# A change to a kernel

A Trainium2 kernel in Tile for eight cores. Each change is traced through the code before it is run; then its result is given, and at the end why.

## The inputs

From the reference program:

~~~python
kernel_name = 'mk_adaln_attn_ffn_d1_seqx_r8_5ad9c4'
~~~

The reference program's inputs, by name, type and shape, before any split over the cores:

~~~text
x: bfloat16 [128, 32, 256]
cond_2048: bfloat16 [128, 256]
L0_cond_rms_weight: bfloat16 [256]
L0_cond_Wk: bfloat16 [256, 256]
L0_cond_Wo: bfloat16 [256, 256]
L0_cond_ln_gamma: bfloat16 [256]
L0_cond_ln_beta: bfloat16 [256]
L0_attn_W_attn: bfloat16 [256, 768]
L0_attn_b_attn: bfloat16 [768]
L0_attn_W_proj: bfloat16 [256, 256]
L0_attn_b_proj: bfloat16 [256]
L0_cond2_W_ih: bfloat16 [256, 768]
L0_cond2_W_hh: bfloat16 [256, 768]
L0_cond2_b_ih: bfloat16 [768]
L0_cond2_b_hh: bfloat16 [768]
L0_ffn_weight: bfloat16 [256, 256]
L0_ffn_scale_weight: bfloat16 [256]
L0_ffn_bias: bfloat16 [256]
~~~

## The kernel

This version passes the check below.

~~~python
import numpy as np
import ml_dtypes
from concourse import bass, mybir
BF = mybir.dt.bfloat16
F32 = mybir.dt.float32
AF = mybir.ActivationFunctionType
OP = mybir.AluOpType
AX = mybir.AxisListType
ROUNDS = [(0, 16), (16, 16)]
CHUNKS = [(0, 8), (8, 8), (16, 8), (24, 4), (28, 1), (29, 2), (31, 1)]
def input_shard_spec():
    return {"x": (("core_a", "core_b", "hbm"), None, None)}
def _pack(d):
    off, arrs, o = {}, [], 0
    for k, a in d.items():
        a = np.asarray(a, dtype=np.float32)
        off[k] = (o, a.shape[1])
        arrs.append(a)
        o += a.shape[1]
    return off, np.concatenate(arrs, axis=1)
def _consts():
    p = np.arange(128)[:, None]
    c = np.arange(512)[None, :]
    c32, c128 = c[:, :32], c[:, :128]
    first = {"BS": (p // 4 == c32), "I128": (p == c128)}
    key, m = p % 32, 2.0 ** (-(8.0 / 32) * 1)
    val = np.where(key <= c32, (key - c32) * m, -30000.0).astype(np.float32)
    hi = val.astype(ml_dtypes.bfloat16).astype(np.float32)
    sel = np.zeros((128, 4))
    sel[0, 0] = sel[0, 2] = sel[1, 2] = sel[0, 3] = 1.0
    sel[1, 1] = sel[1, 3] = 0.5
    second = {
        "TM": (p // 8 == c // 32),
        "I32R": (p % 32 == c128 % 32),
        "I32X": (p % 32 == c // 16),
        "G4": (p // 32 == c128 // 32),
        "ONE32": (p // 32 == c32 // 8),
        "BB": np.where(p < 32, hi, np.where((p < 64) & (key <= c32), val - hi, 0.0)),
        "SEL": sel,
        "FQ": (p // 64 == c32 // 16) & (p % 16 == c32 % 16),
    }
    f = {
        "GM": (p // 8 == c128 // 8),
        "MS": (p % 8 == c[:, :8]),
        "MH": np.where((p // 8) % 4 == c[:, :4], 8.0 ** -0.5, 0.0),
        "MR": (p // 32 == c[:, :4]),
        "MJ": ((p // 16) % 4 == c[:, :4]),
        "EPS": np.full((128, 1), 1e-6),
    }
    (o1, a1), (o2, a2), (o3, a3) = _pack(first), _pack(second), _pack(f)
    return o1, a1.astype(ml_dtypes.bfloat16), o2, a2.astype(ml_dtypes.bfloat16), o3, a3
def kernel(tc, ins, outs):
    nc = tc.nc
    out = outs[0]
    x, cond = ins["x"], ins["cond_2048"]
    o1, a1, o2, a2, o3, a3 = _consts()
    c1_d = nc.inline_tensor(a1, name="c_first")
    c2_d = nc.inline_tensor(a2, name="c_second")
    cf_d = nc.inline_tensor(a3, name="c_f32")
    ET = mybir.EngineType
    with (
        tc.sbuf_pool(name="w", bufs=1) as W,
        tc.sbuf_pool(name="st", bufs=2) as ST,
        tc.psum_pool(name="ps", bufs=1) as PS,
        tc.manual_schedule(engines={ET.PE, ET.Activation, ET.DVE, ET.Pool}),
    ):
        def bank(i, shape=(128, 512), dt=F32):
            return PS.tile(list(shape), dt, tag="b%d" % i, name="b%d" % i)
        def mm(o, l, r, start, stop=True, tp=None):
            nc.tensor.matmul(o, l, r, start=start, stop=stop, skip_group_check=True, tile_position=tp)
        xt = W.tile([128, 4, 256], BF, name="xt")
        c1 = W.tile([128, a1.shape[1]], BF, name="c1")
        c2 = W.tile([128, a2.shape[1]], BF, name="c2")
        cf = W.tile([128, a3.shape[1]], F32, name="cf")
        wk = W.tile([128, 2, 256], BF, name="wk")
        wo = W.tile([128, 2, 256], BF, name="wo")
        watt = W.tile([128, 2, 768], BF, name="watt")
        wproj = W.tile([128, 2, 256], BF, name="wproj")
        wih = W.tile([128, 2, 768], BF, name="wih")
        whh = W.tile([128, 2, 768], BF, name="whh")
        wff = W.tile([128, 2, 256], BF, name="wff")
        wrow = W.tile([2, 128], BF, name="wrow")
        qrow = W.tile([2, 128], BF, name="qrow")
        vrow = W.tile([14, 128], BF, name="vrow")
        brow = W.tile([128, 768], BF, name="brow")
        frow = W.tile([128, 256], BF, name="frow")
        h0r = W.tile([16, 256], BF, name="h0r")
        def wview(n):
            return ins[n].rearrange("(k p) n -> p k n", p=128)
        def rows(n):
            return ins[n].rearrange("(n p) -> n p", p=128)
        def row(n):
            return ins[n].rearrange("(o n) -> o n", o=1)
        zt = W.tile([128, 512], BF, name="zt")
        nc.vector.memset(zt[:], 0.0)
        nc.sync.dma_start(out=xt[:], in_=x.rearrange("(g b) t e -> (b t) g e", g=4))
        nc.scalar.dma_start(out=c1[:], in_=c1_d[:, :])
        nc.sync.dma_start(out=wk[:], in_=wview("L0_cond_Wk"))
        nc.gpsimd.dma_start(out=wrow[:], in_=rows("L0_cond_rms_weight"))
        nc.gpsimd.dma_start(out=qrow[:], in_=cond[1:2, :].rearrange("o (n p) -> (o n) p", p=128))
        nc.sync.dma_start(out=cf[:], in_=cf_d[:, :])
        nc.scalar.preload_act_table_set("natural_log_exp_and_others")
        nc.sync.dma_start(out=wo[:], in_=wview("L0_cond_Wo"))
        nc.sync.dma_start(out=c2[:], in_=c2_d[:, :])
        nc.sync.dma_start(out=watt[:], in_=wview("L0_attn_W_attn"))
        for i, (n, k) in enumerate((("L0_cond_ln_gamma", 2), ("L0_cond_ln_beta", 2), ("L0_attn_b_attn", 6),
                                    ("L0_attn_b_proj", 2), ("L0_ffn_scale_weight", 2))):
            o = (0, 2, 4, 10, 12)[i]
            nc.gpsimd.dma_start(out=vrow[o:o + k, :], in_=rows(n))
        nc.vector.memset(brow[:, 0:384], 0.0)
        nc.vector.memset(brow[:, 384:768], 0.0)
        nc.vector.memset(frow[:], 0.0)
        RR = [W.tile([128, 32], F32, name="R%d" % i) for i in range(4)]
        for r in RR:
            nc.vector.memset(r[:], 0.0)
        nc.sync.dma_start(out=wproj[:], in_=wview("L0_attn_W_proj"))
        nc.sync.dma_start(out=wih[:], in_=wview("L0_cond2_W_ih"))
        nc.sync.dma_start(out=whh[:], in_=wview("L0_cond2_W_hh"))
        nc.gpsimd.dma_start(out=wff[:], in_=wview("L0_ffn_weight"))
        nc.sync.dma_start(out=brow[0:1, :], in_=row("L0_cond2_b_ih"))
        nc.sync.dma_start(out=brow[1:2, :], in_=row("L0_cond2_b_hh"))
        nc.sync.dma_start(out=frow[0:1, :], in_=row("L0_ffn_bias"))
        pid = nc.sync.partition_id()
        nc.sync.dma_start(out=h0r[:], in_=cond[bass.ds(pid * 16, 16), :])
        def C(k):
            src, (o, n) = (c1, o1[k]) if k in o1 else (c2, o2[k])
            return src[:, o:o + n]
        def Cf(k):
            o, n = o3[k]
            return cf[:, o:o + n]
        I128 = C("I128")
        wb = bank(3)
        def warm(n, cols=512):
            for _ in range(n):
                mm(wb[:, 0:cols], zt[:, 0:128], zt[:, 0:cols], start=True)
        whq = W.tile([128, 2, 768], BF, name="whq")
        whn = W.tile([128, 2, 768], BF, name="whn")
        wfs = W.tile([128, 2, 256], BF, name="wfs")
        for dst, gate, f in ((whq, 0, 0.25), (whq, 1, 0.5), (whq, 2, 0.125), (whn, 0, -0.5), (whn, 2, -0.25)):
            gs = slice(gate * 256, gate * 256 + 256)
            nc.gpsimd.tensor_scalar(dst[:, :, gs], whh[:, :, gs], f, 1.0, op0=OP.mult, op1=OP.mult)
        warm(99, 32)
        brp = [bank(kk) for kk in range(2)]
        for kk in range(2):
            for g in range(4):
                mm(brp[kk][:, g * 32: g * 32 + 32],
                   xt[:, g, kk * 128:(kk + 1) * 128], C("BS"), start=(g == 0))
        brT = W.tile([128, 2, 128], BF, name="brT")
        nc.vector.tensor_copy(brT[:, 0, :], brp[0][:, 0:128])
        nc.scalar.copy(brT[:, 1, :], brp[1][:, 0:128])
        wkT = W.tile([128, 2, 256], BF, name="wkT")
        woT = W.tile([128, 2, 256], BF, name="woT")
        def transpose_w(src, tags):
            tps = [bank(tag, (128, 1024), BF) for tag in tags]
            for hk in range(2):
                for ok in range(2):
                    nc.tensor.transpose(tps[hk][:, ok * 128: ok * 128 + 128],
                                        src[:, ok, hk * 128:(hk + 1) * 128], I128)
            return tps
        tpw = transpose_w(wk, (7, 6))
        nc.vector.tensor_copy(wkT[:, 0, :], tpw[0][:, 0:256])
        nc.scalar.copy(wkT[:, 1, :], tpw[1][:, 0:256])
        wqr = W.tile([2, 128], BF, name="wqr")
        nc.vector.tensor_mul(wqr[:], wrow[:], qrow[:])
        kp = bank(1)
        for kk in range(2):
            mm(kp[:, 0:256], brT[:, kk, :], wkT[:, kk, :], start=(kk == 0))
        sq = W.tile([128, 256], BF, name="sq")
        ssq = W.tile([128, 1], F32, name="ssq")
        nc.scalar.activation(sq[:], kp[:, 0:256], AF.Square, accum_out=ssq[:])
        wqp = bank(5, (128, 1024), BF)
        nc.tensor.transpose(wqp[:, 0:2], wqr[:], I128[:2, :2])
        wq = W.tile([128, 2], BF, name="wq")
        nc.vector.tensor_copy(wq[:], wqp[:, 0:2])
        vv = bank(5)
        for hk in range(2):
            for ok in range(2):
                mm(vv[:, hk:hk + 1], wk[:, ok, hk * 128:(hk + 1) * 128], wq[:, ok:ok + 1],
                   start=(hk == 0 and ok == 0))
        vvs = W.tile([128, 2], BF, name="vvs")
        nc.vector.tensor_copy(vvs[:], vv[:, 0:2])
        for kk in range(2):
            mm(vv[:, 8:9], brT[:, kk, :], vvs[:, kk:kk + 1], start=False)
        tpo = transpose_w(wo, (4, 0))
        num = W.tile([128, 1], F32, name="num")
        nc.vector.tensor_copy(num[:], vv[:, 8:9])
        lr = W.tile([128, 1], F32, name="lr")
        rr = W.tile([128, 1], F32, name="rr")
        nc.scalar.activation(lr[:], ssq[:], AF.Ln, scale=1.0 / 256, bias=Cf("EPS"))
        nc.scalar.activation(rr[:], lr[:], AF.Exp, scale=-0.5)
        sr = W.tile([128, 8], F32, name="sr")
        nc.vector.tensor_scalar(sr[:], Cf("MS"), rr[:], num[:], op0=OP.mult, op1=OP.mult)
        sc = W.tile([128, 1], F32, name="sc")
        nc.vector.tensor_mul(sc[:], rr[:], num[:])
        nc.scalar.copy(woT[:, 0, :], tpo[0][:, 0:256])
        nc.vector.tensor_copy(woT[:, 1, :], tpo[1][:, 0:256])
        sp = bank(1)
        mm(sp[:, 0:8], Cf("GM"), sr[:], start=True)
        bwp = bank(2)
        for kk in range(2):
            mm(bwp[:, 0:256], brT[:, kk, :], woT[:, kk, :], start=(kk == 0))
        nm = W.tile([128, 1], F32, name="nm")
        nc.vector.tensor_reduce(nm[:], sp[:, 0:8], axis=AX.X, op=OP.max, negate=True)
        ee = W.tile([128, 8], F32, name="ee")
        den = W.tile([128, 1], F32, name="den")
        es = W.tile([128, 1], F32, name="es")
        nc.scalar.activation(ee[:], sp[:, 0:8], AF.Exp, bias=nm[:], accum_out=den[:])
        nc.scalar.activation(es[:], sc[:], AF.Exp, bias=nm[:])
        brWo = W.tile([128, 256], BF, name="brWo")
        nc.vector.tensor_copy(brWo[:], bwp[:, 0:256])
        xp = [bank(4 + g) for g in range(4)]
        for g in range(4):
            mm(xp[g][:, 0:256], I128, xt[:, g, :], start=True)
        rden = W.tile([128, 1], F32, name="rden")
        nc.vector.reciprocal(rden[:], den[:])
        brWoS = W.tile([128, 256], BF, name="brWoS")
        nc.vector.tensor_scalar(brWoS[:], brWo[:], es[:], rden[:], op0=OP.mult, op1=OP.mult)
        TM = C("TM")
        mv = W.tile([128, 4, 2], F32, name="mv")
        bs = W.tile([128, 4, 6], F32, name="bs")
        lv = W.tile([128, 4], F32, name="lv")
        rs = W.tile([128, 4], F32, name="rs")
        nmr = W.tile([128, 4], F32, name="nmr")
        xh = W.tile([128, 4, 256], BF, name="xh")
        for g in range(4):
            mm(xp[g][:, 0:256], TM[:, g * 128:(g + 1) * 128], brWoS[:], start=False)
        vp = bank(2, (128, 1024), BF)
        nc.tensor.transpose(vp[:, 0:14], vrow[:], I128[:14, :14])
        warm(4)
        def rstd(p):
            s = slice(2 * p, 2 * p + 2)
            nc.scalar.activation(lv[:, s], mv[:, s, 1], AF.Ln, bias=Cf("EPS"))
            nc.scalar.activation(rs[:, s], lv[:, s], AF.Exp, scale=-0.5)
        def nmr_dve(g):
            s = slice(g, g + 1)
            nc.vector.scalar_tensor_tensor(nmr[:, s], mv[:, g, 0:1], -1.0, rs[:, s], op0=OP.mult, op1=OP.mult)
        def xh_act(g):
            s = slice(g, g + 1)
            nc.scalar.activation(xh[:, g, :], xp[g][:, 0:256], AF.Identity, bias=nmr[:, s], scale=rs[:, s])
        def xh_dve(g):
            s = slice(g, g + 1)
            nc.vector.tensor_scalar(xh[:, g, :], xp[g][:, 0:256], mv[:, g, 0:1], rs[:, s], op0=OP.subtract, op1=OP.mult)
        tpk = {}
        def xh_tr(g):
            h, o = g // 2, (g % 2) * 128
            for kk in range(2):
                if (h, kk) not in tpk:
                    tpk[h, kk] = bank(2 * h + kk, (128, 1024), BF)
                nc.tensor.transpose(tpk[h, kk][:, o:o + 128], xh[:, g, kk * 128:(kk + 1) * 128], I128)
        x1T = W.tile([128, 2, 512], BF, name="x1T")
        vc = W.tile([128, 14], F32, name="vc")
        gam, bet = vc[:, 0:2], vc[:, 2:4]
        def x1_half(h):
            cs = slice(h * 256, h * 256 + 256)
            nc.scalar.activation(x1T[:, 0, cs], tpk[h, 0][:, 0:256], AF.Identity, bias=bet[:, 0:1], scale=gam[:, 0:1])
            nc.vector.tensor_scalar(x1T[:, 1, cs], tpk[h, 1][:, 0:256], gam[:, 1:2], bet[:, 1:2], op0=OP.mult, op1=OP.add)
        def bst(g):
            nc.vector.bn_stats(bs[:, g, :], xp[g][:, 0:256])
        def bag(g):
            nc.vector.bn_aggr(mv[:, g, :], bs[:, g, :])
        bv = W.tile([128, 2], BF, name="bv")
        bp = W.tile([128, 2], F32, name="bp")
        bst(0)
        bst(1)
        bag(0)
        nc.vector.tensor_copy(vc[:], vp[:, 0:14])
        bag(1)
        rstd(0)
        bst(2)
        bst(3)
        nc.vector.tensor_copy(bv[:], vc[:, 8:10])
        nmr_dve(0)
        bag(2)
        bag(3)
        xh_act(0)
        xh_dve(1)
        misc = bank(2)
        for ok in range(2):
            for ik in range(2):
                mm(misc[:, ok:ok + 1], wproj[:, ik, ok * 128:ok * 128 + 128], bv[:, ik:ik + 1],
                   start=(ok == 0 and ik == 0))
        xh_tr(0)
        xh_tr(1)
        rstd(1)
        nc.vector.tensor_add(bp[:], misc[:, 0:2], vc[:, 10:12])
        nmr_dve(3)
        xh_dve(2)
        xh_act(3)
        x1_half(0)
        xh_tr(2)
        xh_tr(3)
        x1_half(1)
        qT = W.tile([128, 2, 512], BF, name="qT")
        kT = W.tile([128, 2, 512], BF, name="kT")
        kbd = W.tile([128, 2, 16, 4, 32], BF, name="kbd")
        pk = [bank(4 + hf) for hf in range(2)]
        pq = [bank(6 + hf) for hf in range(2)]
        def qk_mm(dst, off, hf, h):
            cs = slice(h * 256, h * 256 + 256)
            for kk in range(2):
                mm(dst[hf][:, cs], watt[:, kk, off + hf * 128: off + 128 + hf * 128], x1T[:, kk, cs],
                   start=(kk == 0 and h == 0))
        for h in range(2):
            qk_mm(pk, 256, 0, h)
            qk_mm(pq, 0, 0, h)
        for d, o in ((pk, 256), (pq, 0)):
            for h in range(2):
                qk_mm(d, o, 1, h)
        h0 = W.tile([128, 2, 16], BF, name="h0")
        h0q = W.tile([128, 2, 16], BF, name="h0q")
        nc.scalar.activation(kT[:, 0, :], pk[0][:], AF.Identity, bias=vc[:, 6:7])
        nc.vector.tensor_scalar(qT[:, 0, :], pq[0][:], vc[:, 4:5], None, op0=OP.add)
        nc.scalar.activation(kT[:, 1, :], pk[1][:], AF.Identity, bias=vc[:, 7:8])
        nc.scalar.activation(qT[:, 1, :], pq[1][:], AF.Identity, bias=vc[:, 5:6])
        def h0_mm(bk):
            hp = bank(bk, (128, 1024), BF)
            for kk in range(2):
                nc.tensor.transpose(hp[:, kk * 16:kk * 16 + 16], h0r[:, kk * 128:(kk + 1) * 128], I128[:16, :16])
            return hp
        def h0_e(hp):
            v = hp[:, 0:32].rearrange("p (k b) -> p k b", k=2)
            nc.scalar.activation(h0[:], v, AF.Copy, scale=2.0)
            nc.scalar.activation(h0q[:], v, AF.Copy, scale=4.0)
        def kexp(hf, h, eng):
            src = kT[:, hf, :].rearrange("p (b k) -> p b k", k=32)
            if eng == "p":
                nc.gpsimd.tensor_scalar(kbd[:, hf, :, h, :], src, Cf("MH")[:, h:h + 1], 1.0, op0=OP.mult, op1=OP.mult)
            else:
                nc.vector.tensor_scalar(kbd[:, hf, :, h, :], src, Cf("MH")[:, h:h + 1], None, op0=OP.mult)
        qx = [W.tile([128, 32, 4, nq], BF, name="qx%d" % r) for r, (q0, nq) in enumerate(ROUNDS)]
        def qexp(r, hfs=(0, 1), eng="v", js=range(4)):
            q0, nq = ROUNDS[r]
            lo, hi = hfs[0] * 16, hfs[-1] * 16 + 16
            for j in js:
                src = qT[:].rearrange("p f (b q) -> p (f b) q", q=32)[:, lo:hi, q0:q0 + nq]
                if eng == "s":
                    nc.scalar.activation(qx[r][:, lo:hi, j, :], src, AF.Copy, scale=Cf("MR")[:, j:j + 1])
                else:
                    nc.vector.tensor_scalar(qx[r][:, lo:hi, j, :], src, Cf("MR")[:, j:j + 1], None, op0=OP.mult)
        for h in range(4):
            kexp(0, h, "v" if h < 3 else "p")
        qexp(0, (0,))
        kexp(1, 2, "p")
        kexp(1, 3, "p")
        kexp(1, 0, "v")
        kexp(1, 1, "v")
        qexp(0, (1,), js=(0,))
        vcm = W.tile([128, 1024], BF, name="vcm")
        vbd = W.tile([128, 128, 4, 8], BF, name="vbd")
        def v_proj(g):
            pv = bank(2 + g)
            for bb in range(8):
                b = g * 8 + bb
                for kk in range(2):
                    for r in range(4):
                        wv = watt[:, kk, 512:768].rearrange("p (j h d) -> p j h d", h=4, d=8)[:, :, r, :]
                        mm(pv[32 * r:32 * r + 32, bb * 64:bb * 64 + 64],
                           x1T[:, kk, b * 32:b * 32 + 32], wv, start=(bb == 0 and kk == 0), tp=(0, 32 * r))
            return pv
        def v_evac(g, pv):
            nc.scalar.copy(vcm[:, g * 512:(g + 1) * 512], pv[:])
        def vmask(g, r, eng):
            src = vcm[:, g * 512:(g + 1) * 512].rearrange("p (u d) -> p u d", d=8)
            dst = vbd[:, g * 64:(g + 1) * 64, r, :]
            if eng == "s":
                nc.scalar.activation(dst, src, AF.Copy, scale=Cf("MR")[:, r:r + 1])
            elif eng == "v":
                nc.vector.tensor_scalar(dst, src, Cf("MR")[:, r:r + 1], None, op0=OP.mult)
            else:
                nc.gpsimd.tensor_scalar(dst, src, Cf("MR")[:, r:r + 1], 1.0, op0=OP.mult, op1=OP.mult)
        I32R, I32X = C("I32R"), C("I32X")
        P = [W.tile([128, 32, 4, nq], BF, name="P%d" % r) for r, (q0, nq) in enumerate(ROUNDS)]
        Pf = [p[:].rearrange("p f j q -> p (f j q)") for p in P]
        S, dgs, mxs = {}, {}, {}
        def s_bias(r, i, bk):
            q0, nq = ROUNDS[r]
            S[r, i] = bank(bk)
            mm(S[r, i][:].rearrange("p (f q) -> p f q", q=nq), I32R,
               C("BB")[:, q0:q0 + nq].unsqueeze(1).to_broadcast([128, 512 // nq, nq]), start=True)
        def s_mm(r, i):
            q0, nq = ROUNDS[r]
            n = 4 * nq
            for k in range(512 // n):
                f = i * (512 // n) + k
                mm(S[r, i][:, k * n:(k + 1) * n], kbd[:, f // 16, f % 16, :, :].rearrange("p h k -> p (h k)"),
                   qx[r][:, f, :, :].rearrange("p j q -> p (j q)"), start=False)
        def smax(r, i, part=None):
            if (r, i) not in mxs:
                mxs[r, i] = W.tile([128, 16], BF, name="mx%d%d" % (r, i))
            gs = slice(0, 16) if part is None else slice(part * 8, part * 8 + 8)
            nc.vector.tensor_reduce(mxs[r, i][:, gs], S[r, i][:].rearrange("p (b q) -> p b q", q=32)[:, gs, :],
                                    axis=AX.X, op=OP.max, apply_transpose=True, negate=True)
        def sdg(r, i, eng):
            dg = ST.tile([128, 32, 16], BF, name="dg", bufs=4)
            (nc.gpsimd if eng == "p" else nc.vector).tensor_tensor(
                dg[:], mxs[r, i][:].unsqueeze(1).to_broadcast([128, 32, 16]),
                I32X.rearrange("p (q b) -> p q b", b=16), op=OP.mult)
            dgs[r, i] = dg
        def g4(r, i):
            mm(S[r, i][:].rearrange("p (b q) -> p b q", q=32), C("G4"),
               dgs[r, i][:].rearrange("p q b -> p b q"), start=False)
        def pexp(r, i):
            nc.scalar.activation(Pf[r][:, i * 512:(i + 1) * 512], S[r, i][:], AF.Exp)
        wfT = W.tile([128, 2, 256], BF, name="wfT")
        wfq = W.tile([128, 2, 256], BF, name="wfq")
        wfn = W.tile([128, 2, 256], BF, name="wfn")
        attnT = [W.tile([128, 2, 16 * nq], BF, name="attnT%d" % r) for r, (q0, nq) in enumerate(ROUNDS)]
        xnT = W.tile([128, 2, 512], BF, name="xnT")
        AT, RI, SU_, PR = {}, {}, {}, {}
        def su_mm(r, hf, bk):
            q0, nq = ROUNDS[r]
            SU_[r, hf] = bank(bk)
            for j in range(4):
                mm(SU_[r, hf][32 * j:32 * j + 32, 0:16 * nq].rearrange("p (f q) -> p f q", q=nq), C("ONE32"),
                   P[r][:, hf * 16:hf * 16 + 16, j, :], start=True, tp=(0, 32 * j))
        def at_mm(r, hf, bk, bs_=range(16)):
            q0, nq = ROUNDS[r]
            shared = r == 1 and hf == 1
            if shared:
                AT[r, hf] = AT[r, 0][:, 256:512]
            elif bk is not None:
                AT[r, hf] = bank(bk)
            for b in bs_:
                for j in range(4):
                    u = b * 8 + hf * 4 + j
                    f = hf * 16 + b
                    mm(AT[r, hf][32 * j:32 * j + 32, b * nq:(b + 1) * nq],
                       vbd[:, u, :, :].rearrange("p h d -> p (h d)"),
                       P[r][:, f, j, :], start=(b == 0 and not shared), tp=(0, 32 * j))
        LS = {}
        def rinv_ln(r, hf):
            sl = SU_[r, hf][:, 0:16 * ROUNDS[r][1]]
            nc.scalar.activation(sl, sl, AF.Ln)
        def rinv_exp(r, hf):
            n = 16 * ROUNDS[r][1]
            RI[r, hf] = W.tile([128, n], F32, name="ri%d%d" % (r, hf))
            nc.scalar.activation(RI[r, hf][:], SU_[r, hf][:, 0:n], AF.Exp, scale=-1.0)
        RC, RP = {}, {}
        def sums(r, bk):
            nq = ROUNDS[r][1]
            RP[r] = bank(bk)
            for s in range(nq):
                mm(RP[r][:, s * 4:s * 4 + 4], Pf[r][:, s * 128:(s + 1) * 128],
                   C("G4").rearrange("p (h k) -> p h k", k=32)[:, :, 0], start=(s == 0))
        def recip(r, half):
            n = 4 * ROUNDS[r][1]
            if r not in RC:
                RC[r] = (W.tile([128, n], F32, name="rc%d" % r), W.tile([128, n // 4, 4, 4, 8], BF, name="rcx%d" % r))
            cs, ss = slice(half * n // 2, (half + 1) * n // 2), slice(half * n // 8, (half + 1) * n // 8)
            nc.vector.reciprocal(RC[r][0][:, cs], RP[r][:, cs])
            src = RC[r][0][:, cs].rearrange("p (s h) -> p s h", h=4).unsqueeze(3).to_broadcast([128, n // 8, 4, 8])
            for j in range(4):
                nc.gpsimd.tensor_scalar(RC[r][1][:, ss, j, :, :], src, Cf("MJ")[:, j:j + 1], 1.0, op0=OP.mult, op1=OP.mult)
        def spread(r, bk):
            nq = ROUNDS[r][1]
            RP[r, 0] = bank(bk)
            for s in range(nq):
                mm(RP[r, 0][:, s * 32:s * 32 + 32].rearrange("p (f q) -> p f q", q=nq),
                   RC[r][1][:, s].rearrange("p j h d -> p (j h d)"),
                   C("FQ").rearrange("p (f q) -> p f q", q=nq), start=(s == 0))
        def spread_e(r, hf):
            n = 16 * ROUNDS[r][1]
            RI[r, hf] = W.tile([128, n], F32, name="ri%d%d" % (r, hf))
            nc.scalar.copy(RI[r, hf][:], RP[r, 0][:, hf * n:(hf + 1) * n])
        def norm(r, hf):
            n = 16 * ROUNDS[r][1]
            nc.vector.tensor_tensor(attnT[r][:, hf, :], AT[r, hf][:, 0:n], RI[r, hf][:, 0:n], op=OP.mult)
        def proj_x(r, bks):
            q0, nq = ROUNDS[r]
            n = 16 * nq
            tiles = [bank(bk) for bk in bks]
            for ok in range(2):
                split = len(bks) == 2
                PR[r, ok] = tiles[ok][:, 0:n] if split else tiles[0][:, ok * n:(ok + 1) * n]
                for g in range(4):
                    mm(PR[r, ok][:, g * 4 * nq:(g + 1) * 4 * nq].rearrange("p (b t) -> p b t", t=nq),
                       xt[:, g, ok * 128:(ok + 1) * 128],
                       I128.rearrange("p (b t) -> p b t", t=32)[:, :, q0:q0 + nq],
                       start=(g == 0 and (ok == 0 or split)))
        def proj_w(r, ok, ik):
            mm(PR[r, ok], wproj[:, ik, ok * 128:(ok + 1) * 128], attnT[r][:, ik, :], start=False)
        def proj_e(r, ok, eng, lo=0, n=None):
            q0, nq = ROUNDS[r]
            n = nq if n is None else n
            dst = xnT[:, ok, (q0 + lo) * 16:(q0 + lo + n) * 16].rearrange("p (t b) -> p t b", b=16)
            src = PR[r, ok].rearrange("p (b t) -> p t b", t=nq)[:, lo:lo + n, :]
            if eng == "s":
                nc.scalar.activation(dst, src, AF.Identity, bias=bp[:, ok:ok + 1])
            else:
                nc.vector.tensor_scalar(dst, src, bp[:, ok:ok + 1], None, op0=OP.add)
        SEL = C("SEL")
        hs = W.tile([128, 2, 512], BF, name="hs")
        gbk = {}
        def ones(i, n):
            return SEL[:, i:i + 1].to_broadcast([128, n]).rearrange("p (s b) -> p s b", b=16)
        def r_bias(m, bk):
            gbk[0, m] = bank(bk)
            mm(gbk[0, m][:].rearrange("p (s b) -> p s b", b=16), brow[:, m * 128:m * 128 + 128], ones(2, 512), start=True)
        def r_x(s0, ns, kks=(0, 1), ms=(0, 1)):
            for m in ms:
                for kk in kks:
                    mm(gbk[0, m][:, s0 * 16:(s0 + ns) * 16], wih[:, kk, m * 128:m * 128 + 128],
                       xnT[:, kk, s0 * 16:(s0 + ns) * 16], start=False)
        def z_view(k, half):
            return gbk[1, k][:].rearrange("p (s m b) -> p s m b", m=2, b=16)[:, half * 8:half * 8 + 8]
        vb = W.tile([128, 6], F32, name="vb")
        def vb_mm(bk):
            tp = bank(bk)
            for m in range(2):
                mm(tp[:, m:m + 1], brow[:, 256 + m * 128:384 + m * 128], SEL[:, 2:3], start=(m == 0))
                mm(tp[:, 2 + 2 * m:4 + 2 * m], brow[:, 512 + m * 128:640 + m * 128], SEL[:, 1:4:2], start=False)
            return tp
        def copy(eng, dst, src):
            if eng == "s":
                nc.scalar.copy(dst, src)
            else:
                nc.vector.tensor_copy(dst, src)
        def z_seed(k, half, eng, bk=None):
            if bk is not None:
                gbk[1, k] = bank(bk)
            copy(eng, z_view(k, half), vb[:, 0:2].unsqueeze(1).unsqueeze(3).to_broadcast([128, 8, 2, 16]))
        def z_bias(k, half):
            for m in range(2):
                mm(z_view(k, half)[:, :, m, :], brow[:, 256 + m * 128:384 + m * 128], ones(2, 128), start=False)
        def pair_seed(k, bk, ns, eng):
            gbk[2, k] = bank(bk)
            copy(eng, pair_view(k)[:, 0:ns],
                 vb[:, 2:6].rearrange("p (m two) -> p m two", two=2).unsqueeze(1).unsqueeze(3).to_broadcast([128, ns, 2, 16, 2]))
        def pair_bias(k, s0):
            n = (8 - s0) * 16
            for m in range(2):
                for two in range(2):
                    mm(pair_view(k)[:, s0:, m, :, two], brow[:, 512 + m * 128:640 + m * 128], ones((1, 3)[two], n), start=False)
        def z_x(t0, kks=(0, 1), n=8):
            v = gbk[1, (t0 // 8) % 2][:].rearrange("p (s m b) -> p s m b", m=2, b=16)
            s0 = (t0 // 16) * 8 + t0 % 8
            for m in range(2):
                for kk in kks:
                    mm(v[:, s0:s0 + n, m, :], wih[:, kk, 256 + m * 128:256 + m * 128 + 128],
                       xnT[:, kk, t0 * 16:(t0 + n) * 16].rearrange("p (s b) -> p s b", b=16), start=False)
        def pair_view(k):
            return gbk[2, k][:].rearrange("p (s m b two) -> p s m b two", m=2, b=16, two=2)
        def pair_x(k, kks=(0, 1), s0=0, n=8):
            for m in range(2):
                for kk in kks:
                    mm(pair_view(k)[:, s0:s0 + n, m, :, 1], wih[:, kk, 512 + m * 128:512 + m * 128 + 128],
                       xnT[:, kk, k * 128 + s0 * 16:k * 128 + (s0 + n) * 16].rearrange("p (s b) -> p s b", b=16),
                       start=False)
        pv0 = v_proj(0)
        pv1 = v_proj(1)
        v_evac(0, pv0)
        qexp(0, (1,), "s", js=(1, 2, 3))
        v_evac(1, pv1)
        for i in range(2):
            s_bias(0, i, i)
        for i in range(2):
            s_mm(0, i)
        for i in range(2, 4):
            s_bias(0, i, i)
        for i in range(2, 4):
            s_mm(0, i)
        for g in range(2):
            for r in range(4):
                vmask(g, r, "p")
        for ok in range(2):
            nc.gpsimd.tensor_scalar(wfs[:, ok, :], wff[:, ok, :], vc[:, 12 + ok:13 + ok], 0.5, op0=OP.mult, op1=OP.mult)
        smax(0, 0)
        smax(0, 1)
        sdg(0, 0, "v")
        g4(0, 0)
        pexp(0, 0)
        smax(0, 2)
        sdg(0, 1, "v")
        sdg(0, 2, "v")
        hp = h0_mm(4)
        h0_e(hp)
        vbp = vb_mm(6)
        nc.scalar.copy(vb[:], vbp[:, 0:6])
        r_bias(0, 7)
        g4(0, 1)
        pexp(0, 1)
        g4(0, 2)
        pexp(0, 2)
        smax(0, 3)
        sdg(0, 3, "v")
        proj_x(0, (6,))
        s_bias(1, 1, 5)
        su_mm(0, 0, 0)
        rinv_ln(0, 0)
        g4(0, 3)
        pexp(0, 3)
        rinv_exp(0, 0)
        qexp(1, (0,))
        qexp(1, (1,))
        s_bias(1, 0, 4)
        s_mm(1, 0)
        su_mm(0, 1, 2)
        rinv_ln(0, 1)
        rinv_exp(0, 1)
        nc.scalar.preload_act_table(AF.Tanh)
        at_mm(0, 0, 1)
        at_mm(0, 1, 3)
        smax(1, 0)
        sdg(1, 0, "p")
        r_bias(1, 0)
        norm(0, 0)
        proj_w(0, 0, 0)
        proj_w(0, 1, 0)
        norm(0, 1)
        z_seed(0, 0, "s", 2)
        pair_seed(0, 3, 4, "v")
        proj_w(0, 0, 1)
        proj_w(0, 1, 1)
        s_mm(1, 1)
        pair_bias(0, 4)
        proj_e(0, 0, "v", 0, 8)
        proj_e(0, 1, "v", 0, 8)
        smax(1, 1, 0)
        smax(1, 1, 1)
        sdg(1, 1, "p")
        every = [W.tile([128, tn, 256], BF, name="every%d" % i) for i, (t0, tn) in enumerate(CHUNKS)]
        fbk = {}
        with tc.collective(replica_groups=[list(range(8))], shared_outs=[e[:] for e in every],
                           sems=len(CHUNKS)) as cc:
            fill = {e: {t: [] for t in range(34)} for e in "pav"}
            def at(e, t, f, *a):
                fill[e][t].append(lambda: f(*a))
            def run(e, t):
                for f in fill[e][t]:
                    f()
            def sch(t, p=(), act=(), v=()):
                for e, fs in (("p", p), ("a", act), ("v", v)):
                    for f, *args in fs:
                        at(e, t, f, *args)
            def keep(bk, n):
                mm(bank(bk)[:, 0:n], zt[:, 0:128], zt[:, 0:n], start=True)
            sch(0, [(s_bias, 1, 2, 1), (s_mm, 1, 2), (r_x, 4, 4)], [(proj_e, 0, 0, "s", 8, 8), (proj_e, 0, 1, "s", 8, 8)], [(smax, 1, 2, 0)])
            sch(1, [(s_bias, 1, 3, 6), (s_mm, 1, 3), (z_x, 4, (0, 1), 4)], v=[(smax, 1, 2, 1), (sdg, 1, 2, "p")])
            sch(2, [(g4, 1, 0), (pair_x, 0, (0, 1), 4, 4)], [(pexp, 1, 0)], [(smax, 1, 3, 0)])
            sch(3, [(g4, 1, 1), (at_mm, 1, 0, 4, range(7))], [(pexp, 1, 1)], [(smax, 1, 3, 1), (sdg, 1, 3, "p")])
            sch(4, [(at_mm, 1, 0, None, range(7, 9)), (g4, 1, 2), (keep, 5, 256)], [(pexp, 1, 2)])
            sch(5, [(at_mm, 1, 0, None, range(9, 12)), (g4, 1, 3), (keep, 5, 256)], [(pexp, 1, 3)], [(z_seed, 1, 0, "v", 1)])
            sch(6, [(sums, 1, 5), (z_x, 8)], [(pair_seed, 1, 6, 8, "s")], [(recip, 1, 0)])
            sch(7, [(pair_x, 1), (r_x, 8, 8)], v=[(recip, 1, 1)])
            sch(8, [(at_mm, 1, 0, None, range(12, 16)), (at_mm, 1, 1, None, range(8)), (z_bias, 0, 1)])
            sch(9, [(at_mm, 1, 1, None, range(8, 16)), (proj_x, 1, (3,))])
            sch(10, [(spread, 1, 5)], [(spread_e, 1, 0), (spread_e, 1, 1)], [(norm, 1, 0)])
            sch(11, [(proj_w, 1, 0, 0)], [(pair_seed, 2, 5, 8, "s")], [(norm, 1, 1)])
            sch(12, [(proj_w, 1, 1, 0), (proj_w, 1, 0, 1), (proj_w, 1, 1, 1)], [(proj_e, 1, 0, "s")])
            sch(13, [(pair_x, 2, (0,)), (z_x, 16, (0,))], [(proj_e, 1, 1, "s")])
            sch(14, [(pair_x, 2, (1,)), (z_x, 16, (1,))])
            sch(15, [(r_x, 16, 8)])
            sch(17, act=[(pair_seed, 3, 6, 8, "s")])
            sch(18, act=[(z_seed, 1, 1, "s")])
            sch(21, [(pair_x, 3)])
            sch(22, [(z_x, 24)])
            sch(23, [(r_x, 24, 8)])
            def wf_tr():
                fbk["w"] = transpose_w(wfs, (4, 3))
            def wf_e(k):
                nc.scalar.copy(wfT[:, k, :], fbk["w"][k][:, 0:256])
                nc.gpsimd.tensor_scalar(wfq[:, k, :], wfT[:, k, :], 0.5, 1.0, op0=OP.mult, op1=OP.mult)
                nc.gpsimd.tensor_scalar(wfn[:, k, :], wfT[:, k, :], -1.0, 1.0, op0=OP.mult, op1=OP.mult)
            at("p", 16, wf_tr)
            at("a", 16, wf_e, 0)
            at("a", 16, wf_e, 1)
            LAST = len(CHUNKS) - 1
            def halves(ci):
                rows_, fp = CHUNKS[ci][1] * 16, fbk[ci]
                if rows_ <= 32:
                    return [(fp[k % len(fp)][32 * k:32 * k + rows_, 0:128], slice(k * 128, k * 128 + 128), (0, 32 * k))
                            for k in range(2)]
                return [(fp[0][:rows_, 0:256], slice(0, 256), None)]
            def steps(ci):
                t0, tn = CHUNKS[ci]
                return slice(t0 * 16, (t0 + tn) * 16)
            def ffn_bias(ci, bks):
                nt = CHUNKS[ci][1] * 16
                fbk[ci] = [bank(bk) for bk in bks]
                for k, (fp, es, tp) in enumerate(halves(ci)):
                    mm(fp, SEL[:, 0:1].to_broadcast([128, nt]), frow[:, es], start=True, tp=tp)
            def ffn_x(ci):
                hv = halves(ci)
                for kk in range(2):
                    fp, _, tp = hv[kk % len(hv)]
                    mm(fp if tp else fp[:, kk * 128:kk * 128 + 128], xnT[:, kk, steps(ci)], I128, start=False, tp=tp)
            def ffn_mm(ci):
                for kk in range(2):
                    for fp, es, tp in halves(ci):
                        mm(fp, hs[:, kk, steps(ci)], wfT[:, kk, es], start=False, tp=tp)
            def ffn_out(ci):
                t0, tn = CHUNKS[ci]
                mine = W.tile([tn * 16, 256], BF, name="mine%d" % ci)
                for k, (fp, es, tp) in enumerate(halves(ci)):
                    copy("v" if ci == LAST and k == 0 else "s", mine[:, es], fp)
                inc = cc.remote_dma_broadcast_einops(every[ci][:], mine[:], remote_sem=cc.sems[ci],
                                                     repeat="R (t b) e -> S (R b) t e", sizes={"b": 16})
                cc.wait_inc(cc.sems[ci], inc, acquire=[every[ci][:]])
                nc.sync.dma_start(out=out[:, t0:t0 + tn, :], in_=every[ci][:])
            sch(17, [(ffn_bias, 0, (4,)), (ffn_x, 0)])
            sch(18, [(ffn_mm, 0)])
            sch(19, [(ffn_bias, 1, (3,)), (ffn_x, 1)], [(ffn_out, 0)])
            sch(20, [(ffn_mm, 1)], [(ffn_out, 1)])
            sch(24, [(ffn_bias, 2, (4,)), (ffn_x, 2)])
            sch(25, [(ffn_mm, 2)], [(ffn_out, 2)])
            sch(26, [(ffn_bias, 3, (3,)), (ffn_x, 3)])
            sch(27, [(ffn_bias, 4, (4,)), (ffn_x, 4)])
            sch(28, [(ffn_mm, 3)], [(ffn_out, 3)])
            sch(29, [(ffn_mm, 4), (ffn_bias, 5, (3,))], [(ffn_out, 4)])
            sch(30, [(ffn_x, 5), (ffn_bias, 6, (2, 5)), (ffn_x, 6)])
            sch(31, [(ffn_mm, 5)], [(ffn_out, 5)])
            hprev, qcur, nu = h0[:], h0q, None
            for t in range(32):
                rb, zb, pb = (gbk[0, 0], gbk[0, 1]), gbk[1, (t // 8) % 2], gbk[2, t // 8]
                zcol = zb[:].rearrange("p (s m b) -> p s m b", m=2, b=16)[:, (t // 16) * 8 + t % 8]
                rcol = [rb[m][:, t * 16:t * 16 + 16] for m in range(2)]
                pcol = pb[:].rearrange("p (s m b two) -> p s m b two", m=2, b=16, two=2)[:, t % 8]
                def rec(g, w, src, kk, m):
                    l = w[:, kk, g * 256 + m * 128:g * 256 + m * 128 + 128]
                    if g == 2:
                        mm(pcol[:, m], l, src[:, kk, :].unsqueeze(2).to_broadcast([128, 16, 2]), start=False)
                    else:
                        mm(rcol[m] if g == 0 else zcol[:, m, :], l, src[:, kk, :], start=False)
                def seq(w, src, items):
                    for g, kk, m in items:
                        rec(g, w, src, kk, m)
                for g, m in ((2, 0), (2, 1), (0, 0), (0, 1)) if t else ((0, 0), (0, 1), (2, 0), (2, 1)):
                    if t == 0 and g == 0:
                        if m == 0:
                            r_x(0, 4, (0,))
                            pair_x(0, (0,), 0, 4)
                            z_x(0, (0,), 4)
                        r_x(0, 4, (1,), (m,))
                    elif t == 0 and m == 0:
                        pair_x(0, (1,), 0, 4)
                    seq(whq, qcur, [(g, kk, m) for kk in range(2)])
                if t == 0:
                    z_x(0, (1,), 4)
                if nu is not None:
                    for kk in range(2):
                        seq(whn, nu, [(g, kk, m) for g in (0, 2) for m in range(2)])
                for kk in range(2):
                    for m in range(2):
                        rec(1, whq, hprev, kk, m)
                R = RR[2 * (t % 2):2 * (t % 2) + 2]
                for m in range(2):
                    nc.scalar.activation(R[m][:].rearrange("p (b two) -> p b two", two=2)[:, :, 1], rcol[m],
                                         AF.Tanh, scale=0.5)
                Z = ST.tile([128, 2, 16], F32, name="Z")
                nc.scalar.activation(Z[:], zcol, AF.Tanh, scale=0.5)
                so = [rb[m][:, (t - 2) * 16:t * 16] if t > 1 and t not in (7, 15, 23) else ST.tile([128, 32], F32, name="so%d" % m)[:]
                      for m in range(2)]
                N = []
                for m in range(2):
                    pin = pcol[:, m].rearrange("p b two -> p (b two)")
                    nc.vector.tensor_tensor_scan(so[m], R[m][:], pin, 0.0, op0=OP.mult, op1=OP.add)
                    n = ST.tile([128, 16], F32, name="N%d" % m)
                    nc.scalar.activation(n[:], so[m].rearrange("p (b two) -> p b two", two=2)[:, :, 1], AF.Tanh)
                    N.append(n)
                run("p", t)
                run("a", t)
                q = ST.tile([128, 2, 16], BF, name="q")
                nuf = ST.tile([128, 2, 16], BF, name="nuf")
                nc.vector.scalar_tensor_tensor(q[:, :, :], Z[:], 1.0, hprev, op0=OP.add, op1=OP.mult)
                for m in range(2):
                    nc.vector.scalar_tensor_tensor(nuf[:, m, :], Z[:, m, :], -1.0, N[m][:], op0=OP.add, op1=OP.mult)
                hnew = hs[:, :, t * 16:(t + 1) * 16]
                if t == 31:
                    for w, src in ((wfq, q), (wfn, nuf)):
                        for kk in range(2):
                            for fp, es, tp in halves(LAST):
                                mm(fp, src[:, kk, :], w[:, kk, es], start=False, tp=tp)
                    break
                for m in range(2):
                    nc.vector.scalar_tensor_tensor(hnew[:, m, :], q[:, m, :], 0.5, nuf[:, m, :], op0=OP.mult, op1=OP.subtract)
                run("v", t)
                qcur, nu, hprev = q, nuf, hnew
            ffn_out(LAST)
~~~

## The check

Each version is built for the chip and then run in the instruction-level simulator with its race detector on. The run must end, and the outputs must be finite and agree with the reference within bounds. A version can fail by a data race, a semaphore race, a deadlock, NaN or inf, wrong values, a read of memory that it has not written, or a refusal by the build. The simulator fills memory that was never written with NaN and refuses most reads of bytes that still belong to an earlier tile. Tile gives a tile its slot at its first write; tiles of one tag take their slots in the order in which the code first writes them, while other ready work may be reordered; a deadlock over slots is found when the kernel is built.

## Change 1, to the kernel above

~~~diff
--- before.py
+++ after.py
@@ -613,8 +613,9 @@
         proj_w(0, 1, 1)
         s_mm(1, 1)
         pair_bias(0, 4)
-        proj_e(0, 0, "v", 0, 8)
-        proj_e(0, 1, "v", 0, 8)
+        proj_e(0, 0, "v", 0, 4)
+        proj_e(0, 1, "v", 0, 4)
+        proj_e(0, 0, "s", 4, 4)
         smax(1, 1, 0)
         smax(1, 1, 1)
         sdg(1, 1, "p")
@@ -634,7 +635,7 @@
                         at(e, t, f, *args)
             def keep(bk, n):
                 mm(bank(bk)[:, 0:n], zt[:, 0:128], zt[:, 0:n], start=True)
-            sch(0, [(s_bias, 1, 2, 1), (s_mm, 1, 2), (r_x, 4, 4)], [(proj_e, 0, 0, "s", 8, 8), (proj_e, 0, 1, "s", 8, 8)], [(smax, 1, 2, 0)])
+            sch(0, [(s_bias, 1, 2, 1), (s_mm, 1, 2), (r_x, 4, 4)], [(proj_e, 0, 1, "s", 4, 12), (proj_e, 0, 0, "s", 8, 8)], [(smax, 1, 2, 0)])
             sch(1, [(s_bias, 1, 3, 6), (s_mm, 1, 3), (z_x, 4, (0, 1), 4)], v=[(smax, 1, 2, 1), (sdg, 1, 2, "p")])
             sch(2, [(g4, 1, 0), (pair_x, 0, (0, 1), 4, 4)], [(pexp, 1, 0)], [(smax, 1, 3, 0)])
             sch(3, [(g4, 1, 1), (at_mm, 1, 0, 4, range(7))], [(pexp, 1, 1)], [(smax, 1, 3, 1), (sdg, 1, 3, "p")])
@@ -724,18 +725,13 @@
                 def seq(w, src, items):
                     for g, kk, m in items:
                         rec(g, w, src, kk, m)
-                for g, m in ((2, 0), (2, 1), (0, 0), (0, 1)) if t else ((0, 0), (0, 1), (2, 0), (2, 1)):
-                    if t == 0 and g == 0:
-                        if m == 0:
-                            r_x(0, 4, (0,))
-                            pair_x(0, (0,), 0, 4)
-                            z_x(0, (0,), 4)
-                        r_x(0, 4, (1,), (m,))
-                    elif t == 0 and m == 0:
-                        pair_x(0, (1,), 0, 4)
+                for g, m in ((2, 0), (2, 1), (0, 0), (0, 1)):
                     seq(whq, qcur, [(g, kk, m) for kk in range(2)])
                 if t == 0:
-                    z_x(0, (1,), 4)
+                    for kk in range(2):
+                        r_x(0, 4, (kk,))
+                        pair_x(0, (kk,), 0, 4)
+                        z_x(0, (kk,), 4)
                 if nu is not None:
                     for kk in range(2):
                         seq(whn, nu, [(g, kk, m) for g in (0, 2) for m in range(2)])
@@ -757,8 +753,8 @@
                     n = ST.tile([128, 16], F32, name="N%d" % m)
                     nc.scalar.activation(n[:], so[m].rearrange("p (b two) -> p b two", two=2)[:, :, 1], AF.Tanh)
                     N.append(n)
-                run("p", t)
-                run("a", t)
+                for e in ("ap", "pa")[min(t, 1)]:
+                    run(e, t)
                 q = ST.tile([128, 2, 16], BF, name="q")
                 nuf = ST.tile([128, 2, 16], BF, name="nuf")
                 nc.vector.scalar_tensor_tensor(q[:, :, :], Z[:], 1.0, hprev, op0=OP.add, op1=OP.mult)
~~~

### Trace

1. The diff, hunk by hunk.
 - Pre-loop: the two DVE `proj_e(0, ok, "v", 0, 8)` shrink to 4 steps each, and an ACT `proj_e(0, 0, "s", 4, 4)` is added. These read the bank-6 tile (`PR[0, *]`) and write `xnT`.
 - `sch(0)`: the ACT list becomes `(proj_e, 0, 1, "s", 4, 12)`, then `(proj_e, 0, 0, "s", 8, 8)`.
 - Trip 0 of the recurrence: the `whq` products now go first in the order g=2, g=0. Then for each kk come `r_x`, `pair_x` and `z_x` over steps 0 to 3. Touches the R banks (7, 0), the Z bank (2) and the pair bank (3).
 - `run`: at t=0 the order becomes "a" then "p"; later trips keep "p" then "a".

2. Is every column of `xnT` for round 0 still written once? `proj_e` writes `xnT[:, ok, (q0 + lo) * 16:(q0 + lo + n) * 16]` with q0=0. For ok=0: DVE writes columns 0:64, ACT 64:128, ACT 128:256. For ok=1: DVE writes 0:64, and ACT with lo=4, n=12 writes 64:256. The source is `[:, lo:lo + n, :]` of 16 steps, so 4:16 fits exactly. Together the pieces tile 0:256 for both halves, with no overlap and no gap.

3. Who reads these columns, and when? Trip 0's `r_x(0, 4, ..)`, `pair_x(0, .., 0, 4)` and `z_x(0, .., 4)` read columns 0:64 only, which the pre-loop DVE instructions wrote. `r_x(4, 4)` in the "p" list of t=0 reads columns 64:128 of both kk. Its kk=1 half comes now from `(proj_e, 0, 1, "s", 4, 12)` in the "a" list of the same trip. With the old run order the read would be traced ahead of that write and would take unwritten bytes. `for e in ("ap", "pa")[min(t, 1)]` picks index 0, "ap", at t=0, so the write is traced first and Tile gives the PE a wait. For t=1, 17 and 31 the index is 1, "pa". The string iterates as "a", "p", both keys of `fill`; `e` is only a parameter or comprehension name elsewhere, so no closure changes meaning.

4. Later readers: `z_x(4, (0, 1), 4)` at t=1 and `pair_x(0, (0, 1), 4, 4)` at t=2 read 64:128; `z_x(8)` at t=6, `pair_x(1)` and `r_x(8, 8)` at t=7 read 128:256; `ffn_x(0)` at t=17 reads 0:128 and `ffn_x(1)` at t=19 reads 128:256. All stand after trip 0, so the writer precedes each of them.

5. Does reversing "a" and "p" at t=0 upset a tag? The "p" list first writes bank 1 (`s_bias, 1, 2, 1`), whose earlier holder is `AT[0, 0]`, last read by `norm(0, 0)` before the loop. The "a" list reads only bank 6. Bank 6 is retaken by `s_bias, 1, 3, 6` in trip 1, after all five `proj_e` reads are traced. The PE's wait there points backward in the program, so with each compute engine held to program order no cycle forms over slots.

6. Can the DVE and ACT collide on bank 6? DVE reads it for `proj_e(0, 0)` and `proj_e(0, 1)`, then ACT reads it for `proj_e(0, 0, "s", 4, 4)`, right behind. The Trainium skill's PSUM page counts even two reads of one bank and quadrant by ScalarE and VectorE as a collision. Both views come from the single tile `tiles[0]`, and Tile orders any same-bank pair of two engines within a tensor, reads included. The ACT read therefore waits for the DVE ones. The earlier `proj_w` writes on the PE are ordered by data and bank.

7. Is the new ACT instruction legal and fed? It is `AF.Identity` with a `[128,1]` fp32 bias `bp`, PSUM source, bf16 SBUF destination: the same form as the scheduled ones. `bp` was written by DVE long before. Its ACT neighbours are `z_seed(0, 0, "s", 2)` before it and the trip-0 list or Tanh after it; its input is complete with `proj_w(0, 0, 1)`, traced earlier. Table: the active set is Tanh's; the skill's ScalarE page lists identity-type functions as filler in every set, and missing functions get a load anyway.

8. Does moving the recurrence products ahead of the input products change what the written bits do? The PSUM page says a matmul without `first_mm` adds where the bit is set and overwrites where it is clear, and that engine writes leave bits alone. So seeded banks need set bits before the first `start=False`.
 - R banks 7 and 0: `r_bias` uses `start=True` over all 512 columns, so bits are set; `rec` then `r_x` both add.
 - Pair bank 3: the former tile is `AT[0, 1]`, written by `at_mm` with `start` at b=0 in each 32-row quadrant, then columns up to 16*16=256. Bits are set on 0:256 and clear on 256:512. `pair_seed(0, 3, 4, "v")` fills steps 0 to 3, 4*64=256 columns, precisely the set ones. The new first matmul, `rec(2, ..)`, covers columns of step 0, so it adds to the seed. `pair_x` then adds on `two`=1.
 - Steps 4 to 7 of that bank were first written by `pair_bias(0, 4)` before the loop, untouched.
 - Z bank 2: the former tile is `SU_[0, 1]`, written with `start=True` over 256 columns in four quadrants. `z_seed` fills 8*32=256 columns, the same range. `z_x(0, .., 4)` adds, then `rec(1, ..)` adds.
 Every bit is set before the reordered products, so addition order alone changes, a matter of fp32 rounding.

9. Are all products of trip 0 still issued exactly once? Old: `r_x` kk=0 for both m, kk=1 per m; `pair_x` kk=0 and kk=1; `z_x` kk=0 and kk=1. New: the loop over kk issues `r_x(0, 4, (kk,))` with ms=(0, 1), `pair_x(0, (kk,), 0, 4)` and `z_x(0, (kk,), 4)`. Counts match: 4, 4 and 4 matmuls. The `whq` items are the same eight for g in (2, 0). All precede the Tanh reads of `rcol`, `zcol` and the scan of `pcol`. For t=1 to 31 the tuple is the old one, so nothing changes.

10. Inputs of the earlier `rec`: `qcur` is `h0q`, written by `h0_e` on ACT well before the loop; `whq` by GpSimd earlier still. No new name is read. No semaphore or collective line changes, so the broadcasts keep their increments and waits.

11. Weighing: the riskiest new access is `r_x(4, 4)` of trip 0 reading kk=1 columns 64:128, closed by the "ap" order at t=0. The second is the seeded accumulation after the reorder, closed by the column counts of step 8. No fault stands, so a pass is forecast.

Verdict before the run: it passes the check (chance of passing: 94 in 100).

### Result

The version passed the check.

## Why change 1 passed

A near version read memory that it had not written, or went out of bounds:

~~~text
concourse.bass_interp.WorkerFailure: Worker process crashed during simulation: 1 (exit code 1), 2 (exit code 1), 3 (exit code 1), 4 (exit code 1), 5 (exit code 1), 6 (exit code 1), 7 (exit code 1), 8 (exit code 1)
Worker 1 raised RuntimeError: Attempt to read data for sbuf tensor xnT_471 (id: 77) accessed memory that's uninitialized
(The other workers' errors are in this exception's `raised`, and on stderr.)
~~~

From that version to this one:

~~~diff
--- before.py
+++ after.py
@@ -754,6 +754,6 @@
                     nc.scalar.activation(n[:], so[m].rearrange("p (b two) -> p b two", two=2)[:, :, 1], AF.Tanh)
                     N.append(n)
-                run("p", t)
-                run("a", t)
+                for e in ("ap", "pa")[min(t, 1)]:
+                    run(e, t)
                 q = ST.tile([128, 2, 16], BF, name="q")
                 nuf = ST.tile([128, 2, 16], BF, name="nuf")
~~~

The place most easily broken is the kk=1 half of `xnT` columns 64:128. Before the change the DVE call `proj_e(0, 1, "v", 0, 8)` wrote them ahead of the loop. Now `(proj_e, 0, 1, "s", 4, 12)` writes them, and it sits in the "a" list of t=0, while `(r_x, 4, 4)` in the "p" list of the same trip reads columns 64:128 for both kk.

Dependencies follow the order in which the code issues the accesses, so a reader issued before its writer gets no wait for it. `for e in ("ap", "pa")[min(t, 1)]:` gives "ap" at t=0: the ACT writes are issued first and the PE read waits for them.

The near version differs only there: it runs `run("p", t)` and then `run("a", t)` on every trip. Its message names `xnT_471` as uninitialized. The message does not print the reading instruction; it is likely the kk=1 matmul of `r_x(4, 4)`, since trip 0's other `xnT` reads stop at column 64 and the kk=0 half of 64:128 is written before the loop.

The moved `r_x`, `pair_x` and `z_x` calls read only columns 0:64, which the two DVE calls still write.

The trace in hindsight. Step 3 decided it: it found the writer and the reader in one trip, and the "ap" order that puts the write first. One detail of step 3 is false: `e` is not only a parameter or comprehension name elsewhere, since `sch` has it as a loop variable in `for e, fs in`; that name is local to `sch`, so the step's conclusion stands. Step 8's counts hold on recount: 4*64=256 seeded pair columns and 8*32=256 seeded Z columns, both inside the 256 columns set by `at_mm` and `su_mm`. Step 5 argued the absence of a slot cycle; the run settles that, as no deadlock arose. Step 6 rested on Tile ordering same-bank accesses of two engines; the run shows no race in the simulator and says nothing of the chip.

To carry over. When a producer is moved from before a loop into a per-trip work list, check for the first trip that its list is issued ahead of every list that reads those columns, for each half separately.
